# A change to a kernel

A Trainium2 kernel in raw Bass. Each change is traced through the code before it is run; then its result is given, and at the end why.

## The inputs

From the reference program:

~~~python
kernel_name = 'mk_gnn_ffn_d1_gnn_r32_b0f516'
~~~

The reference program's inputs, by name, type and shape:

~~~text
x: float32 [3125, 256]
src: int32 [53125]
dst: int32 [53125]
L0_gnn_Wq: float32 [256, 256]
L0_gnn_bq: float32 [256]
L0_gnn_Wk: float32 [256, 256]
L0_gnn_bk: float32 [256]
L0_gnn_Wv: float32 [256, 256]
L0_gnn_bv: float32 [256]
L0_gnn_Wskip: float32 [256, 256]
L0_gnn_bskip: float32 [256]
L0_gnn_ln1_g: float32 [256]
L0_gnn_ln1_b: float32 [256]
L0_gnn_W1: float32 [256, 1024]
L0_gnn_b1: float32 [1024]
L0_gnn_W2: float32 [1024, 256]
L0_gnn_b2: float32 [256]
L0_gnn_ln2_g: float32 [256]
L0_gnn_ln2_b: float32 [256]
L0_ffn_Wr: float32 [256, 8]
L0_ffn_br: float32 [8]
L0_ffn_W1: float32 [8, 256, 256]
L0_ffn_b1: float32 [8, 256]
L0_ffn_g1: float32 [8, 256]
L0_ffn_be1: float32 [8, 256]
L0_ffn_m1: float32 [8, 256]
L0_ffn_v1: float32 [8, 256]
L0_ffn_W2: float32 [8, 256, 256]
L0_ffn_b2: float32 [8, 256]
L0_ffn_g2: float32 [8, 256]
L0_ffn_be2: float32 [8, 256]
L0_ffn_m2: float32 [8, 256]
L0_ffn_v2: float32 [8, 256]
L0_ffn_Wo: float32 [8, 256, 256]
L0_ffn_bo: float32 [8, 256]
~~~

## The kernel

This version passes the check below. Parts that the changes do not touch are left out, as marked.

~~~python
from contextlib import ExitStack
import concourse.bass as bass
from concourse import mybir
F32 = mybir.dt.float32
BF16 = mybir.dt.bfloat16
F32R = mybir.dt.float32r
I32 = mybir.dt.int32
ALU = mybir.AluOpType
ACT = mybir.ActivationFunctionType
AX = mybir.AxisListType
P = 128
N, HID, E = 3125, 256, 53125
H, D = 4, 64
FF = 4 * HID
NB, BP = 25, 128
# ... lines 16 to 19 left out
LT = 2
TL = LT * P
TILES = (E + TL - 1) // TL
TG, TP = 2, TILES // 2
STEPS = TILES + NB - 1
CP = 8
C = STEPS // CP
SG, SP_ = 2, STEPS // 2
W = LT * CP
CR = 4
RING = CR * CP
# ... lines 31 to 37 left out
SUM_LAG = CP + 8
ADD_LAG = SUM_LAG + 1
LATE = STEPS - SUM_LAG + 1
NQ, NA, NO = 4, 2, 4
FC = FF // P
CW = 4 * BP
# ... lines 44 to 54 left out
QEARLY = 9
# ... lines 56 to 68 left out
def project(nc, ctx, io, keep):
    c = ExitStack()
    with c:
# ... lines 72 to 75 left out
        def sem(name):
            return ctx.enter_context(nc.semaphore(name))
# ... lines 78 to 97 left out
        before = sb("before", [TP, TG, NB])
        ioS = sb("ioS", [NB, STEPS], I32)
        ioSf = sb("ioSf", [NB, STEPS])
# ... lines 101 to 103 left out
        begun = sb("begun", [NB, STEPS])
# ... lines 105 to 110 left out
        n0row = sb("n0row", [1, LT * STEPS + 1])
        pbrow = sb("pbrow", [1, LT * STEPS])
        v1 = sb("v1", [P, LT * STEPS])
        v2 = sb("v2", [P, LT * STEPS])
# ... lines 115 to 132 left out
        ident, iotaF, iotaP, one = keep["ident"], keep["iotaF"], keep["iotaP"], keep["one"]
# ... lines 134 to 145 left out
        def as_made(ps, n):
            return ps[0:n, 0:LT * STEPS].rearrange("p (l s) -> p l s", l=LT)
# ... lines 148 to 191 left out
        def _(pool):
# ... lines 193 to 201 left out
            nc.gpsimd.iota(ioS[:, :], pattern=[[1, STEPS]], base=0, channel_multiplier=0).then_inc(s_iota, 1)
# ... lines 203 to 232 left out
        def _(act):
# ... lines 234 to 240 left out
            for t in range(NB):
# ... lines 242 to 255 left out
                if AT_ENDS < t <= AT_ENDS + H:
# ... lines 257 to 260 left out
                    for l in range(LT):
                        nc.scalar.activation(keep["fwd"][:, :, h, 1 + l:W + 1:LT],
                                             psX[2][0:1, l * STEPS:(l + 1) * STEPS].rearrange("p (c j) -> p c j", c=C), ACT.Copy)
        @block.tensor
        def _(pe):
# ... lines 266 to 283 left out
            for t in range(NB):
# ... lines 285 to 293 left out
                if t == AT_TILES:
# ... lines 295 to 298 left out
                    nc.tensor.matmul(psX[2][0:1, 0:STEPS], ones[0:NB, 0:1], begun[:, :], start=True, stop=True).then_inc(s_tabpe, 1)
                if t == AT_TABLES:
                    pe.wait_ge(s_mins, 3 * LT)
                    for k in range(3):
                        for l in range(LT):
                            for g in range(SG):
                                a = drel[:, g, l * P:(l + 1) * P] if k == 1 else grec[:, g, k * TL + l * P:k * TL + (l + 1) * P]
                                at = l * STEPS + g * SP_
                                last = nc.tensor.transpose(psX[k][:, at:at + SP_], a, ident[0:SP_, 0:SP_])
                    last.then_inc(s_tabpe, 1)
                if t == AT_ROWS:
                    pe.wait_ge(s_srcI, 2)
                    pe.wait_ge(s_dstR, 3)
                    for k, ps in ((0, psX[2]), (1, psX[0]), (2, psX[1])):
                        for l in range(LT):
                            for g in range(SG):
                                at = l * STEPS + g * SP_
# ... lines 316 to 319 left out
        def _(dve):
            dve.wait_ge(s_iota, 2)
            nc.vector.tensor_copy(iotaP[:, :], iop[:, :]).then_inc(s_const, 1)
            nc.vector.tensor_copy(iotaF[:, :], iof[:, :]).then_inc(s_const, 1)
            nc.vector.memset(ones[:, :], 1.0).then_inc(s_const, 1)
            dve.wait_ge(s_const, 3)
            nc.vector.tensor_scalar(ident[:, :], iotaF[:, :], iotaP[:, 0:1], None, ALU.is_equal).then_inc(s_const, 1)
# ... lines 327 to 352 left out
            def records():
# ... lines 354 to 365 left out
                nc.vector.tensor_tensor(before[:, :, :], io25f[:, :].unsqueeze(1).broadcast_to([TP, TG, NB]),
                                        rec[:, :, 2 * TL - 1:2 * TL].broadcast_to([TP, TG, NB]), ALU.is_gt).then_inc(s_before, 1)
# ... lines 368 to 371 left out
            def firsts():
                dve.wait_ge(s_tabpe, 1)
                dve.wait_ge(s_const, 7)
                nc.vector.tensor_tensor(first[:, :], psX[0][0:NB, 0:1], iotaP[0:NB, :], ALU.add).then_inc(s_begun, 1)
                dve.wait_ge(s_begun, 1)
                nc.vector.tensor_scalar(begun[:, :], ioSf[:, :], first[:, 0:1], None, ALU.is_ge).then_inc(s_begun, 1)
            def tiles():
                dve.wait_ge(s_tabpe, 2)
                nc.vector.tensor_scalar(bs[:, :], psX[1][0:SP_, 0:SG], -1.0, None, ALU.add).then_inc(s_tile, 1)
                nc.vector.tensor_scalar(keep["brow"][:, :], psX[2][0:1, 0:STEPS], -1.0, None, ALU.add)
# ... lines 382 to 386 left out
            def query_rows():
# ... lines 388 to 393 left out
                nc.vector.tensor_copy(onesr[:, :], ones[:, 0:1].broadcast_to([P, P]))
# ... lines 395 to 410 left out
            def places():
                dve.wait_ge(s_tabpe, 3)
                nc.vector.tensor_copy(by_step(keep["dstR"][:, :]), as_made(psX[1], P)).then_inc(s_dstR, 1)
                nc.vector.tensor_scalar(by_step(v1[:, :]), as_made(psX[1], P), 0.0, NEG, ALU.is_lt, ALU.mult).then_inc(s_dstR, 1)
                nc.vector.tensor_scalar(by_step(v2[:, :]), as_made(psX[1], P), BP - 1.0, NEG, ALU.is_gt, ALU.mult).then_inc(s_dstR, 1)
            def ends():
                dve.wait_ge(s_tabpe, 4)
                dve.wait_ge(s_edge, 2)
                nc.vector.tensor_copy(by_step(n0row[:, 0:LT * STEPS]), as_made(psX[1], 1)).then_inc(s_edge, 1)
# ... lines 420 to 422 left out
            nxt = n0row[:, 1:LT * STEPS + 1].rearrange("p (c w) -> p c w", w=W)
# ... lines 424 to 465 left out
def attend(nc, ctx, io, keep):
    c = ExitStack()
    with c:
# ... lines 469 to 472 left out
        def sem(name):
            return ctx.enter_context(nc.semaphore(name))
        ident, iotaF, iotaP, one = keep["ident"], keep["iotaF"], keep["iotaP"], keep["one"]
# ... lines 476 to 478 left out
        dstR, valN = keep["dstR"], keep["valN"]
# ... lines 480 to 483 left out
        oh = sb("oh", [P, NO, LT, BP])
        oh0 = sb("oh0", [1, BP])
        prod = sb("prod", [P, 2, LT * HID])
# ... lines 487 to 517 left out
        s_qe, s_prod, s_alpha = sem("s_qe"), sem("s_prod"), sem("s_alpha")
# ... lines 519 to 521 left out
        s_pv, s_oh, s_ohp, s_agg, s_acc = sem("s_pv"), sem("s_oh"), sem("s_oh_pool"), sem("s_agg"), sem("s_acc")
# ... lines 523 to 530 left out
        def walk(at):
            for place in range(STEPS + ADD_LAG):
                at(place // RING, place % RING, place < RING)
        def live(i, j, fresh, lag=0):
            return 0 <= RING * i + j - lag < STEPS
        def staged(i, j, fresh):
            return live(i, j - j % CP, fresh, CP)
        def onehot(b, k):
            if b < STEPS - NO:
                return oh[:, b % RING % NO, k, :]
            n = b - (STEPS - NO)
            return prod[:, n // 2, (n % 2) * LT * BP + k * BP:(n % 2) * LT * BP + (k + 1) * BP]
        def shared(i, j):
            return RING * i + j >= STEPS
        @block.sync
        def _(sp):
# ... lines 547 to 558 left out
            for t in range(QEARLY + CP):
                store(t)
            fetch(2, 0, False)
            for t in range(QEARLY + CP, NB):
                store(t)
            fetch(3, 1, False)
            sp.wait_ge(s_qp, NB)
            for b in range(2):
                sp.wait_ge(s_reso[b], 16 * len(range(b, NB, 2)))
            sp.dma_start(wqs[:, :, :].rearrange("p k (t d) -> p (k t) d", d=HID)[:, 0:CH[0], :], res_v[:, 0:CH[0], :]).then_inc(s_res, 16)
            sp.dma_start(keep["gf"][:, :, :].rearrange("p (k q) n -> p k (q n)", k=KC),
                         io["L0_gnn_W1"].rearrange("(k p) n -> p k n", p=P)).then_inc(s_w1, 16)
            for n, a in (("g1b", "ln1_g"), ("be1", "ln1_b")):
                sp.dma_start(keep[n][:, :], io["L0_gnn_" + a].partition_broadcast(BP)).then_inc(s_row, 16)
            sp.dma_start(keep["b2f"][0:2, :], io["L0_gnn_b2"].partition_broadcast(2)).then_inc(s_row, 16)
            sp.dma_start(keep["b1r"][:, :], io["L0_gnn_b1"].rearrange("(c p) -> c p", p=P)).then_inc(s_row, 16)
            sp.dma_start(io["roots"].rearrange("l (q b) -> q l b", b=16), keep["vf"][:, :, :]).then_inc(s_hvd, 16)
            for cc in range(CR, C):
                fetch(cc, cc % 2, False)
            for b in range(2):
                sp.wait_ge(s_reso[b], 16 * len(range(b, NB, 2)))
        @block.gpsimd
        def _(pool):
            def at(i, j, fresh):
                if not live(i, j, fresh):
                    return
                step = RING * i + j
                if fresh and j == 0:
                    for b in range(KVB):
                        pool.wait_ge(s_kvo[b], 16 * len(range(b, NB, KVB)))
                if not (fresh and j < CP):
                    pool.wait_ge(s_prod, step - CP + 1)
                if not (fresh and j < RING - CP):
                    pool.wait_ge(s_agg, step - (RING - CP) + 1)
                for k in range(LT):
                    nc.gpsimd.indirect_dma_start(
                        out=ring[:, LT * (j % CP) + k, j // CP:j // CP + 2, :].rearrange("p t e -> p (t e)"),
                        out_offset=None, in_=io["kv"],
# ... lines 597 to 607 stand in the diff
                last.then_inc(s_ohp, 1)
        @block.scalar
        def _(act):
            def project_out(t):
                act.wait_ge(s_qp, t + 1)
                if t >= 2:
                    act.wait_ge(s_qlo, t - 1)
                    act.wait_ge(s_reso[t % 2], 16 * (t // 2))
                nc.scalar.activation(qst[:, t % 2, :], psA[t % NA][:, :], ACT.Copy).then_inc(s_qres, 1)
                act.wait_ge(s_qres, t + 1)
                nc.scalar.activation(q3[:, 0, t, :], qst[:, t % 2, 0:HID], ACT.Copy).then_inc(s_qhi, 1)
                nc.scalar.activation(acc[:, t, 0:HID].rearrange("p (k n) -> p k n", k=KC),
                                     iotaF[:, :].unsqueeze(1).broadcast_to([P, KC, P]), ACT.Copy, scale=0.0).then_inc(s_zero, 1)
                act.wait_ge(s_qr1, t + 1)
                nc.scalar.activation(q3[:, 1, t, :], qst[:, t % 2, 0:HID], ACT.Copy).then_inc(s_qmid, 1)
            def starts(m, par):
                nc.scalar.activation(stc[:, par, :, :], keep["startN"][:, bass.ds(W * m, W)].unsqueeze(1).broadcast_to([P, H, W]),
                                     ACT.Copy).then_inc(s_stc, 1)
            for t in range(QEARLY):
                project_out(t)
            def at(i, j, fresh):
                if fresh and QEARLY + j < NB:
                    project_out(QEARLY + j)
                m = CR * i + j // CP - 1
                jj = j % CP
                if staged(i, j, fresh):
                    if jj == 0:
                        if m == 0:
                            starts(0, 0)
                            act.wait_ge(s_mp, T_IN)
                        else:
                            act.wait_ge(s_mv, NV * (m - 1) + V_FAC)
                        nc.scalar.activation(nrow[:, 0:P], psM[0:R, P:2 * P], ACT.Copy).then_inc(s_nrow, 1)
                        if m + 1 < C:
                            starts(m + 1, (m + 1) % 2)
# ... lines 643 to 648 left out
                if live(i, j, fresh, PV_LAG):
                    sj = (j - PV_LAG) % RING
                    bc = CR * i + (j - PV_LAG) // CP
                    act.wait_ge(s_exp, bc + 1)
                    for k in range(LT if shared(i, j) is False else 1):
                        for h in range(H):
                            row = ring[:, LT * (sj % CP) + k, sj // CP, h * HW_:(h + 1) * HW_]
                            last = nc.scalar.activation(row[:, 0:D], row[:, 0:D], ACT.Copy, scale=row[:, D:HW_])
                    last.then_inc(s_pv, 1)
            walk(at)
        @block.tensor
        def _(pe):
            def expand(i, j, fresh):
                step, cc, par, jj = RING * i + j, CR * i + j // CP, j // CP % 2, j % CP
                if jj == 0:
                    pe.wait_ge(s_oht, cc + 1)
                if fresh and j < NB:
                    pe.wait_ge(s_qlo, j + 1)
                if not (fresh and j < NQ):
                    pe.wait_ge(s_prod, step - NQ + 1)
                blk = nc.tensor.value_load(brow[0:1, bass.ds(step, 1)], min_val=0, max_val=NB - 1)
                for k in range(LT):
                    w = LT * jj + k
                    for part in range(3):
                        last = nc.tensor.matmul(psQ[j % NQ][:, k * HID:(k + 1) * HID], ohT[par][:, w * P:(w + 1) * P],
                                                q3[:, part, bass.ds(blk, 1), :].rearrange("p a d -> p (a d)"),
                                                start=(part == 0), stop=(part == 2))
                last.then_inc(s_qe, 1)
            def marks(m):
                pe.wait_ge(s_stc, m + 1)
                nc.tensor.transpose(psM[0:R, P:2 * P], stc[:, m % 2, :, :].rearrange("p h w -> p (h w)"), ident[:, :])
            def rest(i, j, fresh):
                m = CR * i + j // CP - 1
                jj = j % CP if staged(i, j, fresh) else None
                if live(i, j, fresh, SUM_LAG):
                    b = RING * i + j - SUM_LAG
                    sj = (j - SUM_LAG) % RING
                    pe.wait_ge(s_pv, b + 1)
                    if b >= STEPS - PV_LAG:
# ... lines 688 to 695 stand in the diff
                        pe.wait_ge(s_acc, b - NA + 1)
                    for k in range(LT):
                        last = nc.tensor.matmul(psA[sj % NA][0:BP, 0:HALFW], onehot(b, k),
                                                ring[:, LT * (sj % CP) + k, sj // CP, :], start=(k == 0), stop=(k == LT - 1))
                    last.then_inc(s_agg, 1)
                if jj == 0:
                    pe.wait_ge(s_mv, NV * m + V_ALPHA)
                    if m == 0:
                        marks(0)
                    else:
                        pe.wait_ge(s_nrow, m + 1)
                    nc.tensor.transpose(psM[0:R, 0:P], alm[:, :, :].rearrange("p h w -> p (h w)"), ident[:, :]).then_inc(s_mp, 1)
                if jj == 1:
                    pe.wait_ge(s_mv, NV * m + V_F1)
                    nc.tensor.matmul(tails[:, :, 1:W + 1], F1[:, P - 1:P], ident[0:R, 0:R], start=True, stop=True).then_inc(s_mp, 1)
                if jj == 2:
                    pe.wait_ge(s_mv, NV * m + V_INH)
                    nc.tensor.matmul(psR[0:R, 128:129], inh[:, :, :].rearrange("p h w -> p (h w)"), one[0:1, 0:1],
                                     start=True, stop=True).then_inc(s_mp, 1)
                if jj == 3:
                    pe.wait_ge(s_mv, NV * m + V_B1)
                    nc.tensor.matmul(heads[:, :, 0:W], B1[:, 0:1], ident[0:R, 0:R], start=True, stop=True).then_inc(s_mp, 1)
                if jj == 4:
                    pe.wait_ge(s_mv, NV * m + V_FD)
                    nc.tensor.matmul(psR[0:R, 384:385], iv[:, :, :].rearrange("p h w -> p (h w)"), one[0:1, 0:1],
                                     start=True, stop=True).then_inc(s_mp, 1)
                if jj == 5:
                    pe.wait_ge(s_mv, NV * m + V_G)
                    nc.tensor.transpose(psM[:, GM:GM + R], Gm[:, :], ident[0:R, 0:R]).then_inc(s_mp, 1)
                if jj == 6:
                    pe.wait_ge(s_mv, NV * m + V_DIFF)
                    if m + 1 < C:
                        marks(m + 1)
                    pe.wait_ge(s_fx, m + 1)
                    nc.tensor.matmul(psM[0:BP, 400:400 + H], oh0[:, :], fx[:, :], start=True, stop=True).then_inc(s_mp, 1)
            def project(t):
                if t >= NA:
                    pe.wait_ge(s_qres, t - NA + 1)
                for k in range(KC):
                    nc.tensor.matmul(psA[t % NA][:, :], acc[:, t, k * P:(k + 1) * P], wqs[:, k, :], start=(k == 0), stop=False)
                nc.tensor.matmul(psA[t % NA][:, :], onesr[:, :], bqs[:, :], start=False, stop=True).then_inc(s_qp, 1)
# ... lines 737 to 750 stand in the diff
            nc.vector.memset(psM[0:R, 2 * P:2 * P + 1], 0.0).then_inc(s_set, 1)
            nc.vector.memset(tails, NEG).then_inc(s_set, 1)
            nc.vector.memset(heads, NEG).then_inc(s_set, 1)
            dve.wait_ge(s_set, 3)
            def build(turn, cc, q):
                dve.wait_ge(s_bc[q % 2], 16 * turn + 16)
                nc.vector.tensor_scalar(ohT[q % 2][:, :], ohT[q % 2][:, :], iotaP[0:BP, 0:1], None, ALU.is_equal).then_inc(s_oht, 1)
                dve.wait_ge(s_oht, cc + 1)
                nc.vector.tensor_scalar(noh[:, q:q + 1], ohT[q % 2][:, 0:1], -1.0, 1.0, ALU.mult, ALU.add).then_inc(s_noh, 1)
            def remainder(t):
                dve.wait_ge(s_qhi, t + 1)
                nc.vector.tensor_tensor(qst[:, t % 2, 0:HID], qst[:, t % 2, 0:HID], q3[:, 0, t, :], ALU.subtract).then_inc(s_qr1, 1)
            def lowest(t):
                dve.wait_ge(s_qmid, t + 1)
                nc.vector.tensor_tensor(q3[:, 2, t, :], qst[:, t % 2, 0:HID], q3[:, 1, t, :], ALU.subtract).then_inc(s_qlo, 1)
            remainder(0)
            remainder(1)
            lowest(0)
            build(0, 0, 0)
            for t in range(2, QEARLY):
                remainder(t)
                lowest(t - 1)
            def maximum(i, j, part):
                m = CR * i + j // CP - 1
                mpar = (j // CP - 1) % 2
                mv, mp = NV * m, NT * m
                at = (j % CP, part)
                def seen(n):
                    dve.wait_ge(s_mv, mv + n)
                if at == (0, 0):
                    dve.wait_ge(s_alpha, CP * m + CP)
                    nc.vector.tensor_tensor(alm[:, :, :], alpha[:, mpar, :, :],
                                            valN[:, bass.ds(W * m, W)].unsqueeze(1).broadcast_to([P, H, W]), ALU.add).then_inc(s_mv, 1)
                if at == (1, 0):
                    dve.wait_ge(s_mp, mp + T_IN)
# ... lines 786 to 814 left out
                if at == (4, 2):
                    seen(V_BACK)
                    nc.vector.tensor_tensor(iv[:, :, :], back[:, :, 1:W + 1],
                                            keep["nxt"][:, bass.ds(m, 1), :].broadcast_to([1, H, W]), ALU.add).then_inc(s_mv, 1)
                    nc.vector.tensor_tensor(fd[:, :], tails[:, :, 0], back[:, :, 0], ALU.subtract).then_inc(s_mv, 1)
                if at == (5, 0):
                    seen(V_FD)
                    nc.vector.tensor_scalar(fm[:, :], fd[:, :], 0.0, None, ALU.min).then_inc(s_mv, 1)
                    nc.vector.tensor_scalar(oh0[:, :], iotaF[0:1, 0:BP], dstR[0:1, bass.ds(W * m, 1)], None,
                                            ALU.is_equal).then_inc(s_mv, 1)
# ... lines 825 to 840 left out
            def at(i, j, fresh):
                step = RING * i + j
                cc, q, jj = CR * i + j // CP, j // CP, j % CP
                now = staged(i, j, fresh)
                if live(i, j, fresh, ADD_LAG):
                    b = step - ADD_LAG
                    blk = nc.vector.value_load(brow[0:1, bass.ds(b, 1)], min_val=0, max_val=NB - 1)
                if live(i, j, fresh):
                    dve.wait_ge(s_kv[jj], 16 * LT * (cc + 1))
                    dve.wait_ge(s_qe, step + 1)
                    if not (fresh and j < 2):
                        dve.wait_ge(s_alpha, step - 1)
                    nc.vector.tensor_tensor(prod[:, j % 2, :].rearrange("p (k d) -> p k d", k=LT),
                                            psQ[j % NQ][:, :].rearrange("p (k d) -> p k d", k=LT),
                                            ring[:, LT * jj:LT * jj + LT, q + 1, 0:HID], ALU.mult).then_inc(s_prod, 1)
                if now:
                    maximum(i, j, 0)
                if shared(i, j) and live(i, j, fresh, PV_LAG):
                    bp = step - PV_LAG
                    sp_ = (j - PV_LAG) % RING
                    dve.wait_ge(s_exp, bp // CP + 1)
                    row = ring[:, LT * (sp_ % CP) + 1, sp_ // CP, :].rearrange("p (h e) -> p h e", h=H)
                    nc.vector.tensor_tensor(row[:, :, 0:D], row[:, :, 0:D], row[:, :, D:HW_].broadcast_to([P, H, D]),
                                            ALU.mult).then_inc(s_pvd, 1)
                if live(i, j, fresh, SUM_LAG - 1) and not shared(i, j):
                    bo = step - SUM_LAG + 1
                    sj = (j - SUM_LAG + 1) % RING
                    if not (fresh and j < SUM_LAG - 1 + NO):
                        dve.wait_ge(s_agg, bo - NO + 1)
                    nc.vector.tensor_tensor(oh[:, sj % NO, :, :], iotaF[:, 0:BP].unsqueeze(1).broadcast_to([P, LT, BP]),
                                            dstR[:, bass.ds(LT * bo, LT)].unsqueeze(2).broadcast_to([P, LT, BP]),
                                            ALU.is_equal).then_inc(s_oh, 1)
                if now:
                    maximum(i, j, 1)
                if jj == 6 and live(i, j, fresh, -CP):
                    build(2 * i + (q + 1) // 2, cc + 1, (q + 1) % CR)
                if live(i, j, fresh, ADD_LAG):
                    sj = (j - ADD_LAG) % RING
                    dve.wait_ge(s_agg, b + 1)
                    if not (fresh and j < ADD_LAG + 1):
                        dve.wait_ge(s_acc, b)
                    if sj % CP == 0:
                        dve.wait_ge(s_resc, CR * i + (j - ADD_LAG) // CP + 1)
                    row = acc[:, bass.ds(blk, 1), :].rearrange("p a d -> p (a d)")
                    nc.vector.tensor_tensor(row, row, psA[sj % NA][0:BP, 0:HALFW], ALU.add).then_inc(s_acc, 1)
                if now:
                    maximum(i, j, 2)
                if live(i, j, fresh):
                    dve.wait_ge(s_prod, step + 1)
# ... lines 890 to 895 stand in the diff
                    lowest(QEARLY + j - 1)
                if (j - ADD_LAG + 1) % CP == 0 and live(i, j, fresh, ADD_LAG - 1):
                    br = step - ADD_LAG + 1
                    m = CR * i + (j - ADD_LAG + 1) // CP
                    blk = nc.vector.value_load(brow[0:1, bass.ds(br, 1)], min_val=0, max_val=NB - 1)
                    dve.wait_ge(s_mv, NV * m + V_FAC)
                    if fresh and j < ADD_LAG:
                        dve.wait_ge(s_zero, NB)
                    if not (fresh and j < ADD_LAG):
                        dve.wait_ge(s_acc, br)
                    row = acc[:, bass.ds(blk, 1), :].rearrange("p a (h e) -> p (a h) e", h=H)
                    nc.vector.tensor_tensor(row, row, fac[:, :].unsqueeze(2).broadcast_to([BP, H, HW_]), ALU.mult).then_inc(s_resc, 1)
            walk(at)
def tail(nc, ctx, io, keep):
    c = ExitStack()
    with c:
        def sb(name, shape, dt=F32):
            return c.enter_context(nc.sbuf_tensor(name, shape, dt))
        def pb(name, shape):
            return c.enter_context(nc.psum_tensor(name, shape, F32))
        def sem(name):
            return ctx.enter_context(nc.semaphore(name))
        ident, iotaF, iotaP, acc, scT = keep["ident"], keep["iotaF"], keep["iotaP"], keep["acc"], keep["scT"]
        xh = sb("xh", [P, KC, NPAD], F32R)
        xl = sb("xl", [P, KC, NPAD], F32R)
        wm = sb("wm", [P, 4, KC * FF], F32R)
        w1h, w1l = [wm[:, i, :].rearrange("p (k n) -> p k n", k=KC) for i in (0, 1)]
        w2h, w2l = [wm[:, i, :].rearrange("p (m n) -> p m n", m=FC) for i in (2, 3)]
        h1h, h1l, h2h, h2l = [wm[:, i, :].rearrange("p (b k n) -> p b k n", b=2, k=KC) for i in range(4)]
        gT = sb("gT", [P, 2, 4, CW], F32R)
        gTh, gTl = gT[:, 0, :, :], gT[:, 1, :, :]
        ew0 = sb("ew0", [P, 2, 3, CW], F32R)
        hT = sb("hT", [P, 2, 2, KC, CW], F32R)
        hTh, hTl = hT[:, 0, :, :, :], hT[:, 1, :, :, :]
        wTh, wTl = hT[0:NE, 0, :, 0, :], hT[0:NE, 0, :, 1, :]
        tf = sb("tf", [P, 2, CW])
# ... lines 932 to 941 left out
        res0 = keep["wqs"][:, :, :].rearrange("p k (t d) -> p (k t) d", d=HID)
        b1c = sb("b1c", [P, FC])
        g1b, be1, b1r, b2f = keep["g1b"], keep["be1"], keep["b1r"], keep["b2f"]
        g2b, be2 = [sb(n, [BP, HID]) for n in ("g2b", "be2")]
        b2a = sb("b2a", [P, HID], F32R)
        b2s = sb("b2s", [P, 2, HID], F32R)
        row0 = sb("row0", [P, 1])
        ones2 = sb("ones2", [P, P], F32R)
        rec = sb("recden", [BP, NB, H])
        st = sb("st1", [BP, 2, 4, 6])
        mv = sb("mv1", [BP, 3, 4, 2])
        ve = sb("ve1", [BP, 3, 4])
        rs = sb("rs1", [BP, 3, 4])
        nm = sb("nm1", [BP, 4])
        mh = sb("mh1", [BP, 4])
        wr = sb("wr", [P, KC, NE])
        wrs = sb("wrs", [P, KC, 2 * NE], F32R)
        br = sb("br", [BP, NE])
        bo = sb("bo", [NE, HID])
        boh = sb("boh", [NE, HID], F32R)
        bol = sb("bol", [NE, HID], F32R)
        lg = sb("lg", [BP, NB, NE])
        wt = sb("wt", [BP, NB, NE])
        mx = sb("mx", [BP, NB])
        psF = [pb(f"psF{b}", [P, 512]) for b in range(4)]
        psT = pb("psT2", [P, 512])
        psO = [pb(f"psO{b}", [P, 512]) for b in range(3)]
        s_w1, s_row, s_hvd, s_res = keep["s_w1"], keep["s_row"], keep["s_hvd"], keep["s_res"]
        s_row2, s_prm, s_hvl = [sem("t_" + n) for n in ("row2", "prm", "hvl")]
        s_wr, s_xin, s_out = [sem("t_" + n) for n in ("wr", "xin", "out")]
        s_we = [sem(f"t_we{b}") for b in range(4)]
        s_half, s_gl, s_tl, s_wl, s_nm = [sem("t_" + n) for n in ("half", "gl", "tl", "wl", "nm")]
        s_ve = [sem(f"t_ve{k}") for k in range(3)]
        s_rs = [sem(f"t_rs{k}") for k in range(3)]
        s_den, s_y, s_yr, s_st1, s_c1, s_h, s_b2 = [sem("t_" + n) for n in ("den", "y", "yr", "st1", "c1", "h", "b2")]
        s_ob, s_st2, s_c2, s_xb, s_x1, s_st3, s_xn = [sem("t_" + n) for n in ("ob", "st2", "c2", "xb", "x1", "st3", "xn")]
        s_mv = [sem(f"t_mv{k}") for k in range(3)]
        s_pd, s_sc, s_tm, s_wrs, s_lg, s_sm, s_wt = [sem("t_" + n) for n in ("pd", "sc", "tm", "wrs", "lg", "sm", "wt")]
        s_dh, s_wT, s_wd = [sem("t_" + n) for n in ("dh", "wT", "wd")]
        s_ev, s_th, s_wh, s_ex = [sem("t_" + n) for n in ("ev", "th", "wh", "ex")]
        s_ff, s_s, s_o, s_pt = [sem("t_" + n) for n in ("ff", "s", "o", "pt")]
        res_v = io["res"].rearrange("(t p) d -> p t d", p=BP)
        x_f = io["x"][0:FULL * BP].rearrange("(t p) d -> p t d", p=BP)
        x_r = io["x"][FULL * BP:N]
        out_f = io["out"][0:FULL * BP].rearrange("(t p) d -> p t d", p=BP)
        out_r = io["out"][FULL * BP:N]
        def size(g):
            return CH[g]
        def first(g):
            return sum(CH[:g])
        def cols(g):
            return CH[g] * BP if g < NC - 1 else (CH[g] - 1) * BP + RC
        def rows_in(g, u):
            return RC if g == NC - 1 and u == CH[g] - 1 else BP
        def blocks(g):
            return slice(first(g), first(g) + size(g))
        def tokens(g):
            return slice(first(g) * BP, first(g) * BP + cols(g))
        def banks(g):
            return [range(2 * b, min(2 * b + 2, size(g))) for b in range((size(g) + 1) // 2)]
        T_USES = [("T", 0, 0), ("T", 0, 1), ("b1",)]
        for g in range(NC):
            T_USES += [("sc",)] if g == 1 else []
            T_USES += [("X", g - 2, 0), ("X", g - 2, 1), ("R", g - 2)] if g >= 2 else []
            T_USES += [("T", g + 1, 0), ("T", g + 1, 1)] if g + 1 < NC else []
        for g in (NC - 2, NC - 1):
            T_USES += [("X", g, 0), ("X", g, 1), ("R", g)]
        T_USES += [("wT", g) for g in range(NC)]
        TX_USES = [u for u in T_USES if u[0] in "TX"]
        TD_USES = [u for u in T_USES if u[0] not in "TX"]
        O_USES = [("S", g, b) for g in range(NC) for b in range(len(banks(g)))]
        NS = len(O_USES)
        for i in range(1, NJ + 1):
            O_USES += [("L3", i - 1, b) for b in range(len(banks((i - 1) % NC)))]
            if 0 <= i - BIAS < NC:
                O_USES += [("bias", i - BIAS, b) for b in range(len(banks(i - BIAS)))]
        F_USES = [("F", p, 0) for p in range(NPT)] + [("L1", 0, m) for m in range(KC)]
# ... lines 1019 to 1091 left out
        def _(pool):
# ... lines 1093 to 1096 left out
            def columns(kind, g, k):
# ... lines 1098 to 1101 left out
                nc.gpsimd.tensor_tensor(low, tf[:, n % 2, 0:cols(g)], high, ALU.subtract).then_inc(s_tl, 1)
# ... lines 1103 to 1159 left out
        def _(act):
            def columns(kind, g, k):
# ... lines 1162 to 1165 left out
                nc.scalar.activation(tf[:, n % 2, 0:cols(g)], psT[:, 0:cols(g)], ACT.Copy)
# ... lines 1167 to 1171 left out
                    act.wait_ge(s_pt, t_at["X", g - 1, KC - 1] + 1)
                for u in range(size(g)):
                    last = nc.scalar.activation(xn2[:, u, :], acc[:, first(g) + u, 0:HID], ACT.Identity, bias=nm[:, u:u + 1],
                                                scale=rs[:, 2, u:u + 1])
                last.then_inc(s_xn, 1)
            def slot_free(n):
                if n >= 4:
                    kind, i, m = F_USES[n - 4]
                    act.wait_ge(s_gl, low_at[kind, i, m] + 1)
                else:
                    act.wait_ge(s_wd, 4)
            def gelu(p):
                g, m = p // FC, p % FC
                act.wait_ge(s_ff, p + 1)
                slot_free(p)
                if p >= 4:
                    act.wait_ge(s_s, p - 3)
                ps = psF[p % 4][:, 0:cols(g)]
                nc.scalar.activation(gf[:, p % 4, 0:cols(g)], ps, ACT.Gelu, bias=b1c[:, m:m + 1])
                nc.scalar.activation(gTh[:, p % 4, 0:cols(g)], ps, ACT.Gelu, bias=b1c[:, m:m + 1]).then_inc(s_ev, 1)
            def hidden(layer, i):
                e, g = i // NC, i % NC
                for m in range(KC):
                    n = f_at[f"L{layer}", i, m]
                    act.wait_ge(s_ff, n + 1)
                    slot_free(n)
                    ps = psF[n % 4][:, 0:cols(g)]
                    col = KC * e + m
                    bias, scale = scT[:, 2 * layer - 1, col:col + 1], scT[:, 2 * layer - 2, col:col + 1]
                    nc.scalar.activation(gf[:, n % 4, 0:cols(g)], ps, ACT.Relu, bias=bias, scale=scale).then_inc(s_ev, 1)
            def weight_high(e, l):
                n = 4 + 3 * e + l
                act.wait_ge(s_we[n % 4], 16 * (n // 4 + 1))
                nc.scalar.activation(half(e, l, 0), we[:, n % 4, :].rearrange("p (k n) -> p k n", k=KC), ACT.Copy).then_inc(s_wh, 1)
            def exponent(part, a, b):
                act.wait_ge(s_lg, LG_DONE[part])
# ... lines 1208 to 1213 stand in the diff
            for k in range(KC):
                columns("T", 0, k)
            for q in range(4):
                act.wait_ge(s_we[q], 16)
                nc.scalar.activation(w2h[:, 2 * q:2 * q + 2, :], we[:, q, :].rearrange("p (m n) -> p m n", m=2), ACT.Copy).then_inc(s_wh, 1)
            act.wait_ge(s_pd, td_at["b1",] + 1)
            for p in range(NPT):
                g, m = p // FC, p % FC
                gelu(p)
                if m == 0 and g >= 2:
                    plain(g - 2)
                if g >= 2 and m - at_slice(g) in range(KC):
                    columns("X", g - 2, m - at_slice(g))
                if m == 4 and 2 <= g < 5:
                    if g == 2:
                        act.wait_ge(s_pd, td_at["sc",] + 1)
                    weight_high(0, g - 2)
                if m in (5, 6) and g + 1 < NC:
                    columns("T", g + 1, m - 5)
            hidden(1, 0)
            plain(NC - 2)
            for i in range(NJ):
                if i + 1 < NJ:
                    hidden(1, i + 1)
                if i == 0:
                    exponent(0, 0, NBA)
                if i == 3:
                    plain(NC - 1)
                if i == 6:
                    exponent(1, NBA, NB)
                if (i - 1, 1) in LATE_X:
                    columns("X", LATE_X[i - 1, 1], 1)
                hidden(2, i)
                if (i, 0) in LATE_X:
                    columns("X", LATE_X[i, 0], 0)
                e, at = i // NC, i % NC
                if 2 <= at < 5 and e + 1 < NE:
                    weight_high(e + 1, at - 2)
        @block.tensor
        def _(pe):
# ... lines 1254 to 1348 left out
                        nc.tensor.matmul(ps, hi[:, k, at], x1[:, k, :], start=False, stop=False)
                    for k in range(KC):
                        last = nc.tensor.matmul(ps, hi[:, k, at], x0[:, k, :], start=False, stop=(k == KC - 1))
                    last.then_inc(s_ff, 1)
            def third(i):
                e, g = i // NC, i % NC
                pe.wait_ge(s_gl, low_at["L2", i, 1] + 1)
                if g == 0:
                    pe.wait_ge(s_wl, 3 * e + 3)
                hi, lo = half(e, 2, 0), half(e, 2, 1)
                for b, pair in enumerate(banks(g)):
                    ps = output_free(("L3", i, b))
                    for u in pair:
                        n = rows_in(g, u)
                        out = ps[0:n, (u % 2) * HID:(u % 2 + 1) * HID]
                        at = slice(u * BP, u * BP + n)
                        for k in range(KC):
                            nc.tensor.matmul(out, h2h[:, i % 2, k, at], lo[:, k, :], start=(k == 0), stop=False)
                            nc.tensor.matmul(out, h2l[:, i % 2, k, at], hi[:, k, :], start=False, stop=False)
                        for k in range(KC):
                            last = nc.tensor.matmul(out, h2h[:, i % 2, k, at], hi[:, k, :], start=False, stop=(k == KC - 1))
                    last.then_inc(s_o, 1)
            def biases(g):
                pe.wait_ge(s_pd, td_at["wT", g] + 1)
                for b, pair in enumerate(banks(g)):
                    ps = output_free(("bias", g, b))
                    for u in pair:
                        n = rows_in(g, u)
                        out = ps[0:n, (u % 2) * HID:(u % 2 + 1) * HID]
                        at = slice(u * BP, u * BP + n)
                        nc.tensor.matmul(out, wTh[:, g % 2, at], bol[:, :], start=True, stop=False)
                        nc.tensor.matmul(out, wTl[:, g % 2, at], boh[:, :], start=False, stop=False)
                        last = nc.tensor.matmul(out, wTh[:, g % 2, at], boh[:, :], start=False, stop=True)
                    last.then_inc(s_o, 1)
            def keep_busy(n):
# ... lines 1384 to 1390 stand in the diff
            pe.wait_ge(s_row, 64)
            nc.tensor.transpose(psT[:, 0:FC], b1r[:, :], ident[0:FC, 0:FC]).then_inc(s_pt, 1)
            keep_busy(2)
            for p in range(NPT):
                g, m = p // FC, p % FC
                hidden_first(p)
                if g >= 2 and m - at_slice(g) in range(KC):
                    columns("X", g - 2, m - at_slice(g))
                if g >= 2 and m == (6 if g == NC - 1 else 3):
                    router(g - 2)
                if m == 4 and g == 1:
                    bank_free(("sc",))
                    pe.wait_ge(s_sc, 6)
                    for k in range(4):
                        last = nc.tensor.transpose(psT[:, k * NP:(k + 1) * NP], sc[:, k, :], ident[0:NP, 0:NP])
                    last.then_inc(s_pt, 1)
                if m in (5, 6) and g + 1 < NC:
                    columns("T", g + 1, m - 5)
                if p >= S_LAG:
                    hidden_second(p - S_LAG)
            for p in range(NPT - S_LAG, NPT - 1):
                hidden_second(p)
            layer(1, 0)
            hidden_second(NPT - 1)
            for i in range(NJ + 1):
                if i + 1 < NJ:
                    layer(1, i + 1)
                if (i - 1, 1) in LATE_X:
                    columns("X", LATE_X[i - 1, 1], 1)
                if i in LATE_R:
                    router(LATE_R[i])
                if i < NJ:
                    layer(2, i)
                if (i, 0) in LATE_X:
                    columns("X", LATE_X[i, 0], 0)
# ... lines 1426 to 1432 left out
        def _(dve):
            def rows(t, n):
                return t[:, :].unsqueeze(1).broadcast_to([BP, n, HID])
            def x1(t):
                return acc[:, t, 0:HID]
            def values(g):
# ... lines 1439 to 1441 left out
                nc.vector.tensor_tensor(
                    y[:, 0:n, :].rearrange("p t (h d) -> p (t h) d", h=H),
                    acc[:, blocks(g), :].rearrange("p t (h e) -> p (t h) e", h=H)[:, :, 0:D],
                    rec[:, blocks(g), :].rearrange("p t h -> p (t h)").unsqueeze(2).broadcast_to([BP, n * H, D]),
# ... lines 1446 to 1479 left out
                    nc.vector.tensor_tensor(x1(slice(t, t + w)), psO[o_at["S", g, b] % 3][:, 0:w * HID].rearrange("p (u d) -> p u d", u=w),
                                            x1(slice(t, t + w)), ALU.add).then_inc(s_ob, 1)
# ... lines 1482 to 1527 left out
            def logits(g):
# ... lines 1529 to 1531 left out
                nc.vector.tensor_tensor(lg[:, blocks(g), :], got[:, :, 0:NE], br[:, :].unsqueeze(1).broadcast_to([BP, n, NE]),
# ... lines 1533 to 1535 left out
            def softmax_in(part, a, b):
# ... lines 1537 to 1540 left out
                nc.vector.tensor_tensor(lg[:, a:b, :], lg[:, a:b, :], mx[:, a:b].unsqueeze(2).broadcast_to([BP, b - a, NE]),
                                        ALU.subtract).then_inc(s_lg, 1)
            def softmax_out(part, a, b):
# ... lines 1544 to 1548 left out
                nc.vector.tensor_tensor(wt[:, a:b, :], lg[:, a:b, :], mx[:, a:b].unsqueeze(2).broadcast_to([BP, b - a, NE]),
# ... lines 1550 to 1602 left out
            nc.vector.tensor_scalar(row0[:, :], iotaP[:, 0:1], -1.0, 1.0, ALU.mult, ALU.add).then_inc(s_b2, 1)
# ... lines 1604 to 1608 left out
            nc.vector.tensor_scalar(ones2[:, :], iotaF[:, :], 0.0, 1.0, ALU.mult, ALU.add)
            for u in range(2):
                last = nc.vector.scalar_tensor_tensor(out=b2s[:, u, :], in0=b2f[:, :], scalar=iotaP[:, 0:1], in1=b2a[:, :],
# ... lines 1612 to 1681 left out
def build(nc, io):
    io = dict(io)
    io["kv"] = nc.dram_tensor("kv_rows", [NPAD, KVW], F32, kind="Internal").ap()
    io["roots"] = nc.dram_tensor("variance_roots", [2, NE * HID], F32, kind="Internal").ap()
    io["res"] = nc.dram_tensor("residual", [NPAD, HID], F32, kind="Internal").ap()
    io["rec"] = nc.dram_tensor("tile_records", [TILES, 3 * TL], F32, kind="Internal").ap()
    io["drel"] = nc.dram_tensor("step_destinations", [STEPS, TL], BF16, kind="Internal").ap()
    with ExitStack() as ctx:
        keep = {}
        def sb(stack, name, shape, dt=F32):
            keep[name] = stack.enter_context(nc.sbuf_tensor("k_" + name, shape, dt))
        sb(ctx, "ident", [P, P])
        sb(ctx, "iotaF", [P, P])
        sb(ctx, "iotaP", [P, 1])
# ... lines 1696 to 1705 left out
        with ExitStack() as summed:
            sb(summed, "acc", [BP, NB, HALFW])
            with ExitStack() as graph:
# ... lines 1709 to 1712 left out
                sb(graph, "brow", [1, STEPS], I32)
                sb(graph, "srcI", [P, LT * STEPS], I32)
                for n in ("dstR", "startN", "valN"):
                    sb(graph, n, [P, LT * STEPS])
# ... lines 1717 to 1719 left out
                project(nc, ctx, io, keep)
# ... lines 1721 to 1725 left out
def kernel(**inputs):
# ... lines 1727 to 1732 left out
    for name in _INS:
        a = _np.ascontiguousarray(inputs[name])
        arrays[f"in_{name}"] = a
        io[name] = nc.dram_tensor(f"in_{name}", a.shape, _mybir.dt.from_np(a.dtype), kind="ExternalInput").ap()
    io["out"] = nc.dram_tensor("out_0", (N, HID), _mybir.dt.float32, kind="ExternalOutput").ap()
# ... lines 1738 to 1740 left out
~~~

## The check

Each version is built for the chip and then run in the instruction-level simulator with its race detector on. The run must end, and the outputs must be finite and agree with the reference within bounds. A version can fail by a data race, a semaphore race, a deadlock, NaN or inf, wrong values, a read of memory that it has not written, or a refusal by the build. The simulator fills memory that was never written with NaN and refuses most reads of bytes that still belong to an earlier tile.

## Change 1, to the kernel above

~~~diff
--- before.py
+++ after.py
@@ -597,11 +597,8 @@
                         in_offset=bass.IndirectOffsetOnAxis(ap=keep["srcI"][:, LT * step + k:LT * step + k + 1], axis=0)
                     ).then_inc(s_kv[j % CP], 16)
             walk(at)
-            for b in range(LATE, STEPS):
-                if b < STEPS - NO:
-                    pool.wait_ge(s_agg, b - NO + 1)
-                else:
-                    pool.wait_ge(s_alpha, STEPS)
+            for b in range(LATE, STEPS - NO):
+                pool.wait_ge(s_agg, b - NO + 1)
                 for k in range(LT):
                     last = nc.gpsimd.tensor_scalar(onehot(b, k), iotaF[:, 0:BP], dstR[:, LT * b + k:LT * b + k + 1],
                                                    None, ALU.is_equal)
@@ -688,8 +685,10 @@
                         pe.wait_ge(s_pvd, b - (STEPS - PV_LAG) + 1)
                     if b < LATE:
                         pe.wait_ge(s_oh, b + 1)
+                    elif b < STEPS - NO:
+                        pe.wait_ge(s_ohp, b - LATE + 1)
                     else:
-                        pe.wait_ge(s_ohp, b - LATE + 1)
+                        pe.wait_ge(s_oh, LATE + (b - (STEPS - NO)) // 2 + 1)
                     if fresh and j == SUM_LAG:
                         pe.wait_ge(s_qres, NB)
                     if not (fresh and j < SUM_LAG + NA):
@@ -737,14 +736,14 @@
             for t in range(QEARLY):
                 project(t)
             def at(i, j, fresh):
+                if live(i, j, fresh):
+                    expand(i, j, fresh)
+                if fresh and QEARLY + j < NB:
+                    project(QEARLY + j)
                 if j > 0:
                     rest(i, j - 1, fresh)
                 elif not fresh:
                     rest(i - 1, RING - 1, False)
-                if live(i, j, fresh):
-                    expand(i, j, fresh)
-                if fresh and QEARLY + j < NB:
-                    project(QEARLY + j)
             walk(at)
         @block.vector
         def _(dve):
@@ -890,6 +889,14 @@
                     nc.vector.tensor_reduce(alpha[:, q % 2, :, LT * jj:LT * jj + LT].rearrange("p h w -> p w h"),
                                             prod[:, j % 2, :].rearrange("p (k h d) -> p k h d", k=LT, h=H), AX.X, ALU.add
                                             ).then_inc(s_alpha, 1)
+                if 0 <= step - (STEPS + 1) < NO // 2:
+                    n = step - (STEPS + 1)
+                    t = LT * (STEPS - NO + 2 * n)
+                    dve.wait_ge(s_alpha, STEPS)
+                    nc.vector.tensor_tensor(prod[:, n, :].rearrange("p (k n) -> p k n", n=BP),
+                                            iotaF[:, 0:BP].unsqueeze(1).broadcast_to([P, 2 * LT, BP]),
+                                            dstR[:, t:t + 2 * LT].unsqueeze(2).broadcast_to([P, 2 * LT, BP]),
+                                            ALU.is_equal).then_inc(s_oh, 1)
                 if fresh and QEARLY + j < NB:
                     remainder(QEARLY + j)
                 if fresh and QEARLY + j <= NB:
@@ -1208,6 +1215,7 @@
                 nc.scalar.activation(lg[:, a:b, :], lg[:, a:b, :], ACT.Exp).then_inc(s_ex, 1)
             def w1_high(q):
                 nc.scalar.activation(w1h[:, q // 2, (q % 2) * CW:(q % 2 + 1) * CW], gf[:, q, :], ACT.Copy).then_inc(s_wh, 1)
+            nc.scalar.activation(tf[0:1, 0, 0:1], iotaP[0:1, 0:1], ACT.Gelu)
             act.wait_ge(s_w1, 16)
             for q in (0, 2, 1, 3):
                 w1_high(q)
@@ -1384,7 +1392,7 @@
                 for _ in range(n):
                     nc.tensor.matmul(psF[3][:, :].rearrange("p (a n) -> p a n", a=4), ident[:, :],
                                      iotaF[:, :].unsqueeze(1).broadcast_to([P, 4, P]), start=True, stop=True)
-            keep_busy(7)
+            keep_busy(5)
             for k in range(KC):
                 columns("T", 0, k)
             bank_free(("b1",))
~~~

### Trace

1. The hunks, in order.
 - Pool: the loop after `walk(at)` now stops at `STEPS - NO`; the `s_alpha` wait and the last four one-hots go. Touches `prod`, `oh`, `s_ohp`, `s_agg`.
 - PE `rest`: the wait for the last four blocks moves from `s_ohp` to `s_oh`.
 - PE `at`: `expand` and `project` come before `rest` of the previous place. Touches `psQ`, `psA`, `psM`, `psR`.
 - DVE `at`: two new `is_equal` instructions write `prod[:, n, :]` and increment `s_oh`.
 - Tail ACT: a one-element Gelu writes `tf[0:1, 0, 0:1]`.
 - Tail PE: `keep_busy(7)` becomes `keep_busy(5)`.

2. Constants. `TILES` = 208, `STEPS` = 232, `C` = 29, `RING` = 32, `SUM_LAG` = 16, `ADD_LAG` = 17, `LATE` = 217. The walk covers places 0 to 248.

3. Do Pool's counts still match? It builds b = 217..227 and increments `s_ohp` 11 times. PE waits `b - LATE + 1`: 1 at b = 217, 11 at b = 227. The slot guard `s_agg >= b - NO + 1` remains: b = 217 waits for 214, so the aggregation of block 213, the previous user of `oh` slot 1, is complete. The removed wait guarded only `prod`, which Pool no longer writes. Closed.

4. Do the `s_oh` numbers agree? The main DVE one-hot runs where `bo = step - 15` is live and step < 232, so bo = 0..216: 217 increments, equal to `LATE`. The new block fires at steps 233 and 234, making 218 and 219. PE waits `217 + (b-228)//2 + 1`: 218 for b = 228 and 229, 219 for 230 and 231. Every increment of `s_oh` in the printed lines is DVE's, in one program order, so no foreign increment can meet the wait early.

5. Is the layout what `onehot` reads? For n = 0, t = 2·228 = 456, and the output is [P, 4, 128] over 512 elements. Chunk c compares with `dstR` column 456 + c. `onehot(229, 1)` reads `prod[:, 0, 256+128:512]`, chunk 3, column 459 = 2·229+1. For n = 1, t = 460 and the slice ends at 464 = LT·STEPS, inside `dstR`. For b = 231, n in `onehot` is 3, so `prod[:, 1, 256:]`, chunks 2 and 3, columns 462 and 463. Exact.

6. Can the new write meet a reader of `prod`? Its readers are the `tensor_reduce` calls; the last is at step 231 and takes `s_alpha` to 232. `dve.wait_ge(s_alpha, STEPS)` waits for exactly that, and no product is written after step 231. Operands: two SBUF inputs starting at partition 0 and an SBUF output, legal for VectorE. The form is that of the existing `oh` comparison.

7. Can DVE reach step 233 without PE needing those one-hots? At step 233 it adds b = 216, waiting `s_agg >= 217`; at 234, `s_agg >= 218`, which needs Pool's first late one-hot. PE needs the new ones first at b = 228, in `rest` of place 244. No cycle there.

8. The PE reorder: can `expand(p)` wait on something only `rest(p-1)` provides? `s_prod >= p - 3` comes from DVE place p-4. DVE must have finished place p-5, whose addition needs b = p-22; PE has run `rest(p-2)`, b = p-18. The printed `s_mp` wait follows the same pattern: DVE at (1, 0) needs the jj = 0 stage of the preceding place.

9. The tight case is jj = 0, where `s_oht >= cc + 1` comes from `build` at DVE place p-2 (jj = 6). That build precedes DVE's addition at that place, and the stages jj = 5 and jj = 6 belong to `rest(p-3)` and `rest(p-2)`, both issued ahead of `expand(p)`. At the first trip, place 8, DVE place 6 has no maximum work at all. In the middle, place 40, `rest(38)` is already issued. At the last expansion, place 231, jj = 7, there is no `s_oht` wait. Part of `maximum` is left out, but nothing printed at place p-2 needs `rest(p-1)`.

10. Can `project` now block `rest`? At place 9, `project(18)` needs `s_qres >= 17`, from `project_out(16)` at ACT place 7. ACT place 8 then waits for `s_mp >= T_IN`, given by `rest(8)` behind `project(18)`. ACT place 7 comes before that wait, and needs only `s_qlo >= 15`, `lowest(14)` at DVE place 6. The last, `project(24)` at place 15, needs `project_out(22)` at ACT place 13, so ACT places up to 12, jj ≤ 4. PE has by then issued `rest(13)`. The circle does not close.

11. Did anyone use `s_qe` as proof that `rest` was done? It now completes before `rest(p-1)`. The adder waits on `s_agg`, the one-hot writer on `s_agg`, Pool's ring reuse on `s_agg`, ACT's PSUM read on `s_mp`/`s_mv`. `expand` itself guards `psQ` by `s_prod`, `q3` by `s_qlo` and `ohT` by `s_oht`. For `psA`, the last `project` is at place 15, the first aggregation is `rest(16)`, at place 17, with `s_qres >= NB`. Relative order among the `rest` matmuls in `psM` and `psR` is unchanged, so their `start` flags act as before.

12. Tail ACT: the Gelu reads `iotaP`, written in the first phase, and writes one element of `tf`. The later `columns("T", 0, 0)` writes `tf[:, 0, ...]` on the same engine, with no printed wait for the Gelu between. Is that a race? The Trainium skill gives ScalarE a strict FIFO queue; its measured same-engine hazard is read-after-write. Here it is write after write, with `act.wait_ge(s_w1, 16)` and four `w1_high` activations between, and nothing reads the Gelu result. Pool reads `tf` only after the overwriting. The final bytes are those of `columns`; how the detector counts a same-engine overwrite is the remaining doubt. The `columns` writer itself carries no increment and relies on a later ACT instruction's signal, so in-order ACT completion is already assumed.

13. `keep_busy(5)` drops two matmuls into `psF[3]` that signal nothing and feed nothing; only clock warmth changes.

14. Weighing: counts, slices and the PE order all close. The riskiest new access for values is the DVE write into `prod`, closed by `dve.wait_ge(s_alpha, STEPS)` ahead and the `s_oh` wait in PE after. A small risk stays on the unsignalled `tf` overwrite and on the left-out `maximum` lines. The forecast is that the version passes.

Verdict before the run: it passes the check (chance of passing: 84 in 100).

### Result

The version failed with a data race.

~~~text
RaceCondition: Single-core race (core 0)
WRITE(tf) without proper synchronization with prior op WRITE(tf) which is Activation instruction #2064, but this WRITE is only synchronized with Activation instructions through #2063.
Prior Instruction I-23586 : ACT Activation out=[dt.float32@tf_set:[[1024, 1], [1, 1]]] in=[dt.float32@k_iotaP_set:[[1, 1], [1, 1]], 0, 1, 0] func=ActivationFunctionType.Gelu 
Current Instruction I-23593 : ACT Activation wait:S[t_pt]>=1 out=[dt.float32@tf_set:[[1024, 128], [1, 384]]] in=[dt.float32@psT2_set:[[512, 128], [1, 384]], 0, 1, 0] func=ActivationFunctionType.Copy 
~~~

## Trying a fix

The message names two ACT writes of `tf`: the prior one is the added one-element Gelu, Activation #2064; the current one is the Copy in `columns("T", 0, 0)`, over 384 columns of slot 0. The Copy waits only for `t_pt` >= 1, which carries ACT knowledge through #2063, one instruction short. Step 12 of the trace saw the pair but let queue order excuse it. The added line set it off; four `w1_high` calls lie between, signalling `s_wh`, yet ACT never waits for them. A repair that keeps both writes on these bytes of `tf` must order the Gelu's completion before the Copy. Waiting for four `s_wh` increments after that loop does so without a new semaphore or any changed count. The other added writes, into `prod`, have an `s_alpha` wait.

~~~diff
--- before.py
+++ after.py
@@ -1220,4 +1220,5 @@
             for q in (0, 2, 1, 3):
                 w1_high(q)
+            act.wait_ge(s_wh, 4)
             for k in range(KC):
                 columns("T", 0, k)
~~~

The four `w1_high` activations follow the Gelu on ACT, so a wait for their increments covers it before `columns` writes `tf`. They need only the earlier `s_w1` wait, so no circle arises, and no count moves. All printed increments of `s_wh` are ACT's, in program order. Remaining risks are a left-out increment of `s_wh`, or a later fault hidden by this one. A pass is likely. Chance of passing: 88 in 100.

The patched version passed the check.

The run confirms that the order added before `columns` is enough for the check; it was not run on a chip. The patch cures the fault: the Gelu and its place stay. Waiting for 4 is more than the fault needs, since the first `w1_high` increment already follows the Gelu on ACT. An increment on the Gelu itself, with a wait for it on ACT ahead of `columns`, is another place to mend.

## Why change 1 failed

The rule comes from the message: a write must be synchronized with an earlier write of the same bytes, and queue order on ACT does not count. A wait for an increment made by the earlier write, or by a later compute instruction of its engine, supplies that order. Before the change no ACT write of `tf` is printed in the tail ahead of the first `columns`, so its transpose wait was enough.

On a chip, harm is unclear. The skill calls ScalarE's queue strict FIFO, and its measured same-engine hazards are reads after writes; it gives nothing for a ScalarE write after a write. Four activations stand between the Gelu and that write, and its value is never read.

The trace in hindsight. Step 12 found the exact pair and then let it go: "The Trainium skill gives ScalarE a strict FIFO queue; its measured same-engine hazard is read-after-write." Queue order was taken as completion order. The `act.wait_ge(s_w1, 16)` it named is a DMA's signal and carries nothing of the Gelu.

Its last support was half an argument. That the `columns` writer "relies on a later ACT instruction's signal" is a pattern that orders only those who wait for that signal, directly or through another engine's wait and signal. The patched version completes it: `s_wh` is the later signal, and ACT now waits for it.

In several printed places the kernel does not leave the order within one engine to its queue: for example, `project_out` increments `s_qres` and then has `act.wait_ge(s_qres, t + 1)` before ACT reads `qst`, and DVE waits `s_set >= 3` on its own memsets.

Step 9 says that DVE place 6 "has no maximum work at all"; that holds, since staging begins at place 8. The recounts in steps 3 to 5 hold. Step 10 is too narrow where it says that ACT place 7 "needs only `s_qlo >= 15`": `project_out(16)` also waits on `s_qp`, `s_reso` and `s_qr1`. The printed sources of `s_qp` and `s_qr1`, `project(16)` and `remainder(16)` at place 7, do not need `rest(8)`, so this was not the fault.

To carry over. When an instruction with a dummy output is added on ScalarE, list the next writer of those bytes, the same engine's included, and look for a semaphore that the dummy, or a later compute instruction of its engine, increments and that writer waits on, directly or through another engine's wait and signal, or for an explicit drain between the two; ScalarE's strict FIFO issue does not satisfy the race detector. The rule as shown is not one for every engine: `keep_busy` writes `psF[3]` again and again on TensorE with no wait between, and the kernel before the change and the patched version, which both hold it, passed.
